# A change to a kernel

A Trainium2 kernel in raw Bass. Each change is traced through the code before it is run; then its result is given, and at the end why.

## The inputs

From the reference program:

~~~python
kernel_name = 'mk_gnn_resnorm_d4_gnn_r8_24d7ff'
~~~

The reference program's inputs, by name, type and shape:

~~~text
x: float32 [512, 512]
src: int32 [16384]
dst: int32 [16384]
edge_attr_4: float32 [16384, 4]
edge_attr_8: float32 [16384, 8]
L0_gnn_W: float32 [8, 64, 512]
L0_gnn_a: float32 [8, 128]
L1_gnn_Wq: float32 [512, 2048]
L1_gnn_bq: float32 [2048]
L1_gnn_Wk: float32 [512, 2048]
L1_gnn_bk: float32 [2048]
L1_gnn_Wv: float32 [512, 2048]
L1_gnn_bv: float32 [2048]
L1_gnn_Wskip: float32 [512, 2048]
L1_gnn_bskip: float32 [2048]
L1_gnn_Wlin: float32 [2048, 512]
L1_gnn_blin: float32 [512]
L1_gnn_gamma: float32 [512]
L1_gnn_beta: float32 [512]
L2_gnn_W_up0: float32 [128, 128]
L2_gnn_W_up1: float32 [128, 128]
L2_gnn_W_mlp1: float32 [8, 64]
L2_gnn_W_mlp2: float32 [64, 64]
L2_gnn_W_mlp3: float32 [64, 64]
L2_gnn_W_mlp4: float32 [64, 512]
L2_gnn_W_out0: float32 [256, 128]
L2_gnn_W_out1: float32 [256, 128]
L3_gnn_W1: float32 [512, 1024]
L3_gnn_att_src1: float32 [4, 256]
L3_gnn_att_dst1: float32 [4, 256]
L3_gnn_b1: float32 [1024]
L3_gnn_W2: float32 [1024, 1024]
L3_gnn_att_src2: float32 [4, 256]
L3_gnn_att_dst2: float32 [4, 256]
L3_gnn_b2: float32 [1024]
L3_gnn_fcW: float32 [1024, 512]
L3_gnn_fcb: float32 [512]
~~~

## The kernel

This version passes the check below. Parts that the changes do not touch are left out, as marked.

~~~python
from contextlib import ExitStack
import concourse.bass as bass
from concourse import mybir
F32 = mybir.dt.float32
F32R = mybir.dt.float32r
BF16 = mybir.dt.bfloat16
F16 = mybir.dt.float16
I32 = mybir.dt.int32
U32 = mybir.dt.uint32
ALU = mybir.AluOpType
ACT = mybir.ActivationFunctionType
AX = mybir.AxisListType
P = 128
N = 512
D = 512
E = 16384
NB = N // P
KB = D // P
ET = E // P
UNIT = 4 * P
NU = E // UNIT + NB - 1
REC = 16
NEG = -1.0e30
# ... lines 24 to 28 left out
MUL = 128
HID = 64
SILU_2MOM = 1.679177
SPLIT_PASSES = ((0, 0), (0, 1), (1, 0))
class Steps:
    def __init__(self, eng, sem, turn=0, per_turn=0):
        self.eng, self.sem, self.base, self.n, self.per_turn = eng, sem, turn * per_turn, 0, per_turn
    def link(self, instruction):
        self.mark(instruction)
        self.wait()
    def mark(self, instruction):
        instruction.then_inc(self.sem, 1)
        self.n += 1
    def wait(self):
        self.eng.wait_ge(self.sem, self.base + self.n)
    def done(self):
        assert self.n == self.per_turn, self.n
def graph_kernel(nc, x, src, dst, ea, ef, w0, a0, wq, bq, wk, bk, wv, bv, wskip, bskip, wlin, blin, gamma, beta,
# ... lines 47 to 49 left out
    with ctx:
        def sem(name):
            return ctx.enter_context(nc.semaphore(name))
        def sb(name, shape, dt=F32, where=ctx):
            return where.enter_context(nc.sbuf_tensor(name, shape, dt))
        ps = [ctx.enter_context(nc.psum_tensor(f"bank{b}", [P, 512], F32)) for b in range(8)]
        records = nc.dram_tensor("records", [(NU + 1) * UNIT, REC], F32)
        xup_dram = nc.dram_tensor("xup_dram", [N, 4 * MUL], F32)
        ident = sb("ident", [P, P])
        ones = sb("ones", [P, P])
        iota = sb("iota", [P, N])
# ... lines 61 to 69 left out
        s_stage = [sem(f"s_stage{b}") for b in range(2)]
        s_wh, s_split = sem("s_wh"), sem("s_split")
        s_b1 = sem("s_load_bias1")
        s_gate_dve, s_gate_pool, s_gate_sp = sem("s_gate_dve"), sem("s_gate_pool"), sem("s_gate_sp")
        def psum4(b):
            return ps[b][:, :].rearrange("p (c n) -> p c n", c=4)
        def layernorm(dve, s, s_var, s_std, src_t, dst_t):
            for c in range(NB):
                s.mark(dve.bn_stats(ln_stat[:, c, :], src_t[:, c, :]))
            s.wait()
            for c in range(NB):
                s.mark(dve.bn_aggr(ln_mv[:, c, :], ln_stat[:, c, :]))
            s.wait()
            dve.tensor_scalar(ln_std[:, :], ln_mv[:, :, 1], EPS, None, ALU.add).then_inc(s_var, 1)
# ... lines 84 to 88 left out
            s.wait()
# ... lines 90 to 93 left out
        wA, wB, wC = ([sb(f"w{n}{part}", [P, KB, D], F32R, lay1) for part in ("_hi", "_lo")] for n in "ABC")
# ... lines 95 to 108 left out
        def split_weights(pool, i, job):
            half, turn = job % 2, i * (3 - job % 2) + job // 2
            w = (wA, wB, wC, wA, wB)[job]
            pool.wait_ge(s_stage[half], turn * 16 + 16)
            pool.sem_inc(s_gate_pool, 1)
            pool.tensor_copy(w[0][:, :, :], stage[:, half, :, :]).then_inc(s_wh, 1)
            pool.wait_ge(s_wh, i * 5 + job + 1)
            pool.sem_inc(s_gate_pool, 1)
            pool.tensor_tensor(w[1][:, :, :], stage[:, half, :, :], w[0][:, :, :].bitcast(F32), ALU.subtract)\
                .then_inc(s_split, 1)
        with ExitStack() as c0:
# ... lines 120 to 160 left out
            s_idx, s_att, s_x, s_w0, s_a0, s_fill = (sem(n) for n in ("s_idx", "s_att", "s_x", "s_w0", "s_a0", "s_fill"))
            s_const, s_ident, s_iota, s_tot, s_off = (sem(n) for n in ("s_const", "s_ident", "s_iota", "s_tot", "s_off"))
            s_loc, s_pos, s_rec, s_cp = (sem(n) for n in ("s_loc", "s_pos", "s_rec", "s_cp"))
            s_sent = [sem(f"s_sent{b}") for b in range(2)]
            s_fillset, s_oh, s_ohfree, s_cnt, s_cs = (sem(n) for n in ("s_fillset", "s_oh", "s_ohfree", "s_cnt", "s_cs"))
            s_t0, s_t0c, s_xh, s_xhc, s_zero = (sem(n) for n in ("s_t0", "s_t0c", "s_xh", "s_xhc", "s_zero"))
            s_mT, s_mTc = sem("s_mT"), sem("s_mTc")
            s_v0, s_diag, s_sjb, s_ts, s_em, s_ex = (sem(n) for n in ("s_v0", "s_diag", "s_sjb", "s_ts", "s_em", "s_ex"))
            s_nm, s_xT, s_xTc, s_o, s_y, s_vl0 = (sem(n) for n in ("s_nm", "s_xT", "s_xTc", "s_o", "s_y", "s_vl0"))
            s_ln0, s_ln0r, s_lnx0, s_xT0, s_xT0c = (sem(n) for n in ("s_ln0", "s_ln0r", "s_lnx0", "s_xT0", "s_xT0c"))
            with nc.Block() as block:
# ... lines 172 to 195 left out
                def _(pool):
                    pool.iota(iota_i[:, :], pattern=[[1, N]], base=0, channel_multiplier=0).then_inc(s_iota, 1)
# ... lines 198 to 209 left out
                    pool.tensor_copy(rec[:, :, 12].bitcast(I32), src_i[:, :]).then_inc(s_rec, 1)
# ... lines 211 to 218 left out
                    def send(i, first):
                        for b in range(2):
                            if not first:
                                pool.wait_ge(s_sent[b], i * 64)
                            pool.tensor_copy(rbuf[:, b, :, :], rec[:, bass.ds(i * 8 + b * 4, 4), :]).then_inc(s_cp, 1)
                            pool.tensor_copy(ibuf[:, b, :], pos_i[:, bass.ds(i * 8 + b * 4, 4)]).then_inc(s_cp, 1)
                            pool.wait_ge(s_cp, i * 4 + b * 2 + 2)
                            pool.sem_inc(s_gate_pool, 1)
# ... lines 227 to 246 left out
                def _(pe):
# ... lines 248 to 272 left out
                    for c in range(NB):
                        pe.matmul(ps[4 + c][:, :], zero_b[:, 0:P], zero_b[:, :], start=True, stop=False,
                                  skip_group_check=True)
# ... lines 276 to 284 left out
                    for c in range(NB):
                        mm = pe.matmul(ps[4 + c][:, :], zero_b[:, 0:P], zero_b[:, :], start=False, stop=True,
                                       skip_group_check=True)
# ... lines 288 to 318 left out
                def _(act):
# ... lines 320 to 322 left out
                    for n in range(2 * KB):
                        act.wait_ge(s_t0, n + 1)
                        t = xT if n < KB else w0T
                        act.activation(t[:, n % KB, :], ps[n % 2][:, :], ACT.Copy).then_inc(s_t0c, 1)
                    for c in range(NB):
                        act.wait_ge(s_xh, c + 1)
                        act.activation(xh[:, c, :], ps[c % 2][:, :], ACT.Copy).then_inc(s_xhc, 1)
                    with act.Fori(0, H0) as h:
                        act.wait_ge(s_sjb, h + 1)
                        def tsum_step(c):
                            act.wait_ge(s_em, h * 4 + c + 1)
                            act.activation(tsum[:, c % 2, :], ps[0][:, :], ACT.Identity,
                                           bias=sij[:, 1, c, bass.ds(h, 1)]).then_inc(s_ts, 1)
# ... lines 336 to 339 left out
                        def evac_step(c):
                            act.wait_ge(s_xT, h * 4 + c + 1)
                            act.wait_ge(s_o, h * 4 + c + 1)
                            act.activation(exT[:, c % 2, :, :].rearrange("p g n -> p (g n)"), ps[2 + c % 2][:, :],
                                           ACT.Copy).then_inc(s_xTc, 1)
# ... lines 345 to 357 left out
                    for k in range(KB):
                        act.wait_ge(s_xT0, k + 1)
                        act.activation(xT[:, k, :], ps[k % 2][:, :], ACT.Copy).then_inc(s_xT0c, 1)
                @block.vector
                def _(dve):
# ... lines 363 to 378 left out
                    s.wait()
# ... lines 380 to 382 left out
                    s.wait()
# ... lines 384 to 395 left out
                    s.wait()
# ... lines 397 to 405 left out
                    with dve.Fori(0, ET // 4) as i:
                        for k in range(4):
# ... lines 408 to 410 left out
                            dve.tensor_scalar(ohs[:, k, :], iota_h[:, :], src_f[:, bass.ds(i * 4 + k, 1)], None,
                                              ALU.is_equal).then_inc(s_oh, 1)
                    dve.wait_ge(s_xhc, NB)
                    dve.wait_ge(s_a0, 32)
                    for c in range(NB):
                        for j in range(2):
                            s.mark(dve.tensor_tensor(prod[:, j, :], xh[:, c, :], a_b[:, j, :, :].rearrange("p h f -> p (h f)"), ALU.mult))
                        s.wait()
# ... lines 419 to 421 left out
                        s.wait()
# ... lines 423 to 425 left out
                    s.wait()
                    for c in range(NB):
                        ins = dve.tensor_scalar(nomask[:, c, :], count[:, c, :], 0.0, NEG, ALU.is_equal, ALU.mult)
                    ins.then_inc(s_cs, 1)
# ... lines 430 to 436 left out
                    with dve.Fori(0, H0) as h:
                        v = Steps(dve, s_vl0, h, 12)
                        dve.wait_ge(s_ts, h * 4 + 4)
                        dve.tensor_tensor(diag[:, :, :], ident[:, None, :].to_broadcast([P, NB, P]),
                                          sij[:, 0, :, bass.ds(h, 1)].to_broadcast([P, NB, P]), ALU.mult).then_inc(s_diag, 1)
                        def score(c):
                            dve.wait_ge(s_ts, h * 4 + c + 5)
                            dve.sem_inc(s_gate_dve, 1)
                            dve.tensor_tensor_reduce(esc[:, c % 2, :], tsum[:, c % 2, :], maskT[:, c, :], 1.0, -3.0e38,
                                                     ALU.mult, ALU.max, emx[:, c % 2:c % 2 + 1]).then_inc(s_em, 1)
# ... lines 447 to 452 left out
                            dve.tensor_scalar(nmx[:, c:c + 1], nmx[:, c:c + 1], -1.0, None, ALU.mult).then_inc(s_nm, 1)
                        def result(c):
# ... lines 455 to 457 left out
                            dve.scalar_tensor_tensor(y0[:, c, bass.ds(h * F0, F0)], ps[4 + c % 2][:, 0:F0],
                                                     rinv[:, c:c + 1], xs[:, c, bass.ds(h * F0, F0)],
                                                     ALU.mult, ALU.add).then_inc(s_y, 1)
# ... lines 461 to 472 left out
        with ExitStack() as c1:
# ... lines 474 to 491 left out
            s_bv, s_bTp, s_bT, s_xs1 = (sem(n) for n in ("s_bv", "s_bTp", "s_bT", "s_xs1"))
            s_full, s_free, s_hi, s_nm1, s_e1, s_c1, s_n1 = (sem(n) for n in ("s_full", "s_free", "s_hi", "s_nm1", "s_e1", "s_c1", "s_n1"))
            s_vt, s_vlo, s_xl, s_d1, s_h1v, s_xlast = (sem(n) for n in ("s_vt", "s_vlo", "s_xl", "s_d1", "s_h1v", "s_xlast"))
            s_ln1a, s_ln1ar, s_ln1b, s_ln1br = (sem(n) for n in ("s_ln1a", "s_ln1ar", "s_ln1b", "s_ln1br"))
# ... lines 496 to 498 left out
            with nc.Block() as block:
# ... lines 500 to 525 left out
                def _(pe):
# ... lines 527 to 536 left out
                    def product(bank, left, lcols, right, start=True, stop=True):
                        for k in range(KB):
                            for n, (a, b) in enumerate(SPLIT_PASSES):
                                mm = pe.matmul(bank, left[a][:, k, lcols], right[b][:, k, :],
                                               start=(start and k == 0 and n == 0),
                                               stop=(stop and k == KB - 1 and n == len(SPLIT_PASSES) - 1),
                                               skip_group_check=True)
# ... lines 544 to 584 left out
                    for c in range(NB):
                        for k in range(KB):
                            for part in range(2):
                                mm = pe.matmul(ps[c][:, k * P:(k + 1) * P], xa_s[part][:, k, c * P:(c + 1) * P], ident_r[:, :],
                                               start=False, stop=(k == KB - 1 and part == 1), skip_group_check=True)
                    mm.then_inc(s_xlast, 1)
                @block.scalar
                def _(act):
                    act.activation(xT_s[0][:, :, :], xT[:, :, :], ACT.Copy).then_inc(s_xs1, 1)
                    act.activation(ident_r[:, :], ident[:, :], ACT.Copy).then_inc(s_bT, 1)
                    act.wait_ge(s_bTp, 1)
                    act.activation(bT[:, :, :].rearrange("p a b -> p (a b)"), ps[4][:, 0:48], ACT.Copy).then_inc(s_bT, 1)
                    act.wait_ge(s_bT, 2)
                    with act.Fori(0, H1) as i:
                        h = act.snap((H1 - 1) - i)
                        for j, (t, base) in enumerate(((q_or_v, GQ), (k_or_p, GK))):
                            for c in range(KB):
                                act.wait_ge(s_full, i * GROUPS + base + c + 2)
                                act.activation(t[0][:, c, :], ps[4 + c][:, :], ACT.Identity,
                                               bias=bT[:, j, bass.ds(h * KB + c, 1)]).then_inc(s_hi, 1)
                        def scaled(c):
                            act.wait_ge(s_c1, i * 4 + c + 3)
                            act.activation(pn1[:, c, :], pc1[:, c % 2, :], ACT.Copy, scale=ri1[:, c:c + 1])\
                               .then_inc(s_n1, 1)
                        for c in range(NB):
                            act.wait_ge(s_nm1, i * 4 + c + 1)
                            act.wait_ge(s_c1, i * 4 + c + 1)
                            act.activation(pr1[:, c % 2, :], sm1[:, c % 2, :], ACT.Exp, bias=nm1[:, c:c + 1],
                                           scale=SCALE1).then_inc(s_e1, 1)
# ... lines 614 to 616 left out
                        for c in range(NB):
                            act.wait_ge(s_vt, i * 4 + c + 1)
                            act.activation(q_or_v[0][:, c, :], vt1[:, c % 2, :], ACT.Copy).then_inc(s_hi, 1)
                        for c in range(NB):
                            act.wait_ge(s_full, i * GROUPS + GT + c + 2)
                            act.activation(k_or_p[0][:, :, c * P:(c + 1) * P], psum4(4 + c), ACT.Copy).then_inc(s_hi, 1)
                        for c in range(KB):
                            act.wait_ge(s_full, i * GROUPS + GA + c + 2)
                            act.activation(xa_s[0][:, c, :], ps[4 + c][:, :], ACT.Identity,
                                           bias=bT[:, 2, bass.ds(h * KB + c, 1)]).then_inc(s_hi, 1)
# ... lines 627 to 629 left out
                def _(dve):
# ... lines 631 to 635 left out
                    dve.tensor_tensor(xT_s[1][:, :, :], xT[:, :, :], xT_s[0][:, :, :].bitcast(F32), ALU.subtract)\
                       .then_inc(s_xs1, 1)
                    dve.wait_ge(s_bT, 2)
                    with dve.Fori(0, H1) as i:
                        h = dve.snap((H1 - 1) - i)
                        v = Steps(dve, s_d1, i, 12)
                        def low(t, base, hi_base, bias):
                            for c in range(KB):
                                dve.wait_ge(s_hi, i * 20 + hi_base + c + 1)
                                dve.sem_inc(s_gate_dve, 1)
                                dve.scalar_tensor_tensor(t[1][:, c, :], ps[4 + c][:, :], bT[:, bias, bass.ds(h * KB + c, 1)],
                                                         t[0][:, c, :].bitcast(F32), ALU.add, ALU.subtract).then_inc(s_free, 1)
                        low(q_or_v, GQ, HQ, 0)
                        low(k_or_p, GK, HK, 1)
                        def score(c):
# ... lines 651 to 653 left out
                            dve.tensor_tensor_reduce(sm1[:, c % 2, :], ps[4 + c][:, :], nomask[:, c, :], 1.0, -3.0e38,
                                                     ALU.add, ALU.max, mx1[:, c:c + 1]).then_inc(s_free, 1)
                            dve.wait_ge(s_free, i * GROUPS + GS + c + 5)
                            dve.tensor_scalar(nm1[:, c:c + 1], mx1[:, c:c + 1], -SCALE1, None, ALU.mult).then_inc(s_nm1, 1)
                        def weigh(c):
# ... lines 659 to 661 left out
                            v.link(dve.tensor_tensor_reduce(pc1[:, c % 2, :], pr1[:, c % 2, :], count[:, c, :], 1.0, 0.0,
                                                            ALU.mult, ALU.add, dn1[:, c:c + 1]))
                            v.link(dve.tensor_scalar(dn1[:, c:c + 1], dn1[:, c:c + 1], 1.0e-30, None, ALU.max))
                            v.link(dve.reciprocal(ri1[:, c:c + 1], dn1[:, c:c + 1]))
# ... lines 666 to 674 left out
                        v.done()
                        dve.wait_ge(s_bv, 16)
                        def v_low(c):
                            dve.wait_ge(s_hi, i * 20 + HV + c + 1)
                            dve.tensor_tensor(q_or_v[1][:, c, :], vt1[:, c % 2, :], q_or_v[0][:, c, :].bitcast(F32),
                                              ALU.subtract).then_inc(s_vlo, 1)
                        for c in range(NB):
# ... lines 682 to 686 left out
                            dve.tensor_tensor(vt1[:, c % 2, :], ps[4 + c][:, :], bvb[:, bass.ds(h, 1), :].rearrange("p a c -> p (a c)"),
                                              ALU.add).then_inc(s_vt, 1)
# ... lines 689 to 692 left out
                        for c in range(NB):
                            dve.wait_ge(s_hi, i * 20 + HT + c + 1)
                            dve.tensor_tensor(k_or_p[1][:, :, c * P:(c + 1) * P], psum4(4 + c),
                                              k_or_p[0][:, :, c * P:(c + 1) * P].bitcast(F32), ALU.subtract).then_inc(s_free, 1)
                        low(xa_s, GA, HA, 2)
                    s = Steps(dve, s_h1v)
                    dve.wait_ge(s_xlast, 1)
                    for c in range(NB):
                        s.mark(dve.tensor_copy(h1[:, c, :], ps[c][:, :]))
                    s.wait()
                    layernorm(dve, s, s_ln1a, s_ln1ar, h1, h1)
                    for c in range(NB):
                        s.mark(dve.tensor_tensor(h1[:, c, :], h1[:, c, :], gamma_b[:, :], ALU.mult))
                    s.wait()
                    for c in range(NB):
                        s.mark(dve.tensor_tensor(h1[:, c, :], h1[:, c, :], beta_b[:, :], ALU.add))
                    s.wait()
                    for c in range(NB):
                        s.mark(dve.tensor_tensor(h1[:, c, :], h1[:, c, :], xs[:, c, :], ALU.add))
                    s.wait()
                    layernorm(dve, s, s_ln1b, s_ln1br, h1, xs)
        lay1.close()
        lay3 = ExitStack()
        w31_sb = sb("w31_sb", [P, KB, W3], F32, lay3)
        w32_sb = sb("w32_sb", [P, W3 // P, W3], F32, lay3)
        fcw_sb = sb("fcw_sb", [P, W3 // P, D], F32, lay3)
        fcb_b = sb("fcb_b", [P, D], F32, lay3)
        b3row = sb("b3row", [W3 // P, 2, P], F32, lay3)
        s_w3 = [sem(f"s_w3_{n}") for n in range(3)]
        s_b3 = sem("s_b3")
        with ExitStack() as c2:
            def t2(name, shape, dt=F32):
                return sb(name, shape, dt, c2)
# ... lines 726 to 733 stand in the diff
            rb = t2("rb", [P, 2, 4, REC])
            sg = t2("sg", [P, 2, 4, 4 * MUL])
# ... lines 736 to 752 stand in the diff
            assert NU == 2 * LOOPS + 1
            with nc.Block() as block:
                @block.sync
                def _(sp):
                    sp.dma_start(wup[:, 0, :], wup0).then_inc(s_w2, 16)
# ... lines 758 to 765 stand in the diff
                        sp.wait_ge(s_msg, u * 4 + 4)
                        sp.sem_inc(s_gate_sp, 1)
                        sp.dma_start(rb[:, b, :, :], records.ap()[bass.ds(u * UNIT, UNIT), :].rearrange("(p t) k -> p t k", p=P))\
                            .then_inc(s_rl[b], 16)
                    load(0, 0)
                    load(1, 1)
                    sp.wait_ge(s_upc, NB)
                    sp.dma_start(xup_dram.ap().rearrange("(c p) d -> p c d", p=P), xup[:, :, :]).then_inc(s_xup, 16)
                    sp.dma_start(w31_sb[:, :, :], w31.rearrange("(k p) c -> p k c", p=P)).then_inc(s_w3[0], 16)
                    sp.dma_start(w32_sb[:, :, :], w32.rearrange("(k p) c -> p k c", p=P)).then_inc(s_w3[1], 16)
                    sp.dma_start(fcw_sb[:, :, :], fcw.rearrange("(k p) c -> p k c", p=P)).then_inc(s_w3[2], 16)
                    sp.dma_start(fcb_b[:, :], fcb.partition_broadcast(P)).then_inc(s_b3, 16)
                    sp.dma_start(b3row[:, 0, :], b31.rearrange("(c p) -> c p", p=P)).then_inc(s_b3, 16)
                    sp.dma_start(b3row[:, 1, :], b32.rearrange("(c p) -> c p", p=P)).then_inc(s_b3, 16)
                    with sp.Fori(0, LOOPS) as j:
                        load(j * 2 + 2, 0)
# ... lines 782 to 804 stand in the diff
                        for c in range(NB):
                            part = xs[:, c, 0:MUL] if m == 0 else xs[:, c, MUL + m - 1:D:3]
                            mm = pe.transpose(ps[m % 2][:, c * P:(c + 1) * P], part, ident[:, :])
                        mm.then_inc(s_uT, 1)
                    pe.wait_ge(s_uTc, 4)
                    for c in range(NB):
                        if c >= 2:
                            pe.wait_ge(s_upc, c - 1)
                        for m in range(4):
                            mm = pe.matmul(ps[2 + c % 2][:, m * MUL:(m + 1) * MUL], uT[:, m, c * P:(c + 1) * P],
                                           wup[:, min(m, 1), :], start=True, stop=True)
                        mm.then_inc(s_up, 1)
                    pe.wait_ge(s_upc, NB)
                    def edge_mlp(u, turn, b, step):
                        if step == 0:
                            pe.wait_ge(s_rl[b], turn * 16 + 16)
# ... lines 821 to 857 stand in the diff
                    weights(0, 0, 0)
# ... lines 859 to 870 stand in the diff
                            pe.wait_ge(s_mT2c, m - 1)
                        for g in range(NB):
                            col = (g * 8 + m) * MUL
                            mm = pe.transpose(ps[4 + m % 2][:, g * P:(g + 1) * P], acc[:, col:col + MUL], ident[:, :])
                        mm.then_inc(s_mT2, 1)
                    pe.wait_ge(s_mT2c, 8)
                    for c in range(NB):
                        if c >= 2:
                            pe.wait_ge(s_o2c, c - 1)
                        for m in range(4):
                            a, b = (0, 1) if m == 0 else (1 + m, 4 + m)
                            for half, blk in enumerate((a, b)):
                                mm = pe.matmul(ps[c % 2][:, m * MUL:(m + 1) * MUL], mT[:, blk, c * P:(c + 1) * P],
                                               wout[:, min(m, 1), half, :], start=(half == 0), stop=(half == 1))
                        mm.then_inc(s_o2, 1)
                @block.scalar
                def _(act):
# ... lines 888 to 911 stand in the diff
                    root(act, s_ln2, s_ln2r)
# ... lines 913 to 945 stand in the diff
                        for half in range(2):
# ... lines 947 to 964 stand in the diff
                        sc2 = 1.0 / (16.0 * 10.0)
                        s.mark(dve.scalar_tensor_tensor(y2[:, c, 0:MUL], ps[c % 2][:, 0:MUL], sc2, xs[:, c, 0:MUL], ALU.mult, ALU.add))
                        dve.scalar_tensor_tensor(y2[:, c, MUL:].rearrange("p (v m) -> p m v", m=3),
                                                 ps[c % 2][:, MUL:].rearrange("p (m v) -> p m v", m=3), sc2,
                                                 xs[:, c, MUL:].rearrange("p (v m) -> p m v", m=3),
                                                 ALU.mult, ALU.add).then_inc(s_o2c, 1)
                    s.wait()
                    dve.wait_ge(s_o2c, NB)
                    layernorm(dve, s, s_ln2, s_ln2r, y2, xs)
        with ExitStack() as c3:
            def t3_(name, shape, dt=F32):
                return sb(name, shape, dt, c3)
            K3 = W3 // P
            FB = F3 // P
            att_b = t3_("att_b", [P, 2, 2, H3, F3])
            b3T = t3_("b3T", [P, 2, K3])
            hs3 = t3_("hs3", [P, NB, W3])
            o3T = [t3_("o3T0", [P, K3, N]), w31_sb[:, :, :].rearrange("p k (a n) -> p (k a) n", n=N)]
            sd3 = t3_("sd3", [P, 2, NB, H3])
            diag3 = t3_("diag3", [P, NB, P])
            ts3, l3, lm3, e3, pc3 = (t3_(n, [P, 2, N]) for n in ("ts3", "l3", "lm3", "e3", "pc3"))
            pn3 = t3_("pn3", [P, NB, N])
            junk3 = pn3[:, :, :].rearrange("p c (a f) -> p (c a) f", f=F3)
            pT3 = t3_("pT3", [P, NB, N])
            mx3, nm3, dn3, ri3 = (t3_(n, [P, 4]) for n in ("mx3", "nm3", "dn3", "ri3"))
            hcur = t3_("hcur", [P, NB, F3])
            y3 = hs3[:, :, 0:D]
            s_att3, s_b3p, s_b3T, s_loops, s_y3, s_out = (sem(n) for n in ("s_att3", "s_b3p", "s_b3T", "s_loops", "s_y3", "s_out"))
            s_ln3, s_ln3r, s_x3, s_x3c, s_v3 = (sem(n) for n in ("s_ln3", "s_ln3r", "s_x3", "s_x3c", "s_v3"))
            q = {n: sem(f"s3_{n}") for n in ("hp", "hc", "dg", "bc", "t", "l", "e", "nm", "c", "n", "p", "pc", "g", "oc",
                                             "cur", "v", "vl")}
            NH = 2 * NB
            def conv_tensor(pe, j, w_sb, kc, in_T):
                for c in range(NB):
                    for half in range(2):
                        n = 2 * c + half
                        if n >= 2 or j:
                            pe.wait_ge(q["hc"], j * NH + n - 1)
                        for k in range(kc):
                            mm = pe.matmul(ps[n % 2][:, :], in_T[:, k, c * P:(c + 1) * P],
                                           w_sb[:, k, half * 512:(half + 1) * 512], start=(k == 0), stop=(k == kc - 1))
                        mm.then_inc(q["hp"], 1)
                with pe.Fori(j * H3, (j + 1) * H3) as t:
# ... lines 1008 to 1026 left out
            def conv_scalar(act, j, out_T):
                for n in range(2 * NB):
                    act.wait_ge(q["hp"], j * NH + n + 1)
                    act.activation(hs3[:, n // 2, (n % 2) * 512:(n % 2 + 1) * 512], ps[n % 2][:, :], ACT.Copy)\
                        .then_inc(q["hc"], 1)
                with act.Fori(j * H3, (j + 1) * H3) as t:
                    h = t - j * H3
                    act.wait_ge(q["bc"], t + 1)
                    def plus(c):
                        act.wait_ge(q["l"], t * 4 + c + 1)
                        act.activation(ts3[:, c % 2, :], ps[2][:, :], ACT.Identity, bias=sd3[:, 1, c, bass.ds(h, 1)])\
# ... lines 1038 to 1042 left out
                    def transposed(c):
                        act.wait_ge(q["p"], t * 4 + c + 5)
                        act.wait_ge(q["g"], t * 2 + 2)
                        act.activation(pT3[:, :, c * P:(c + 1) * P], psum4(4 + c % 2), ACT.Copy).then_inc(q["pc"], 1)
# ... lines 1047 to 1058 left out
                    for f in range(FB):
                        act.wait_ge(q["g"], t * 2 + f + 3)
                        act.activation(out_T[:, bass.ds(h * FB + f, 1), :].rearrange("p a n -> p (a n)"), ps[6 + f][:, :],
                                       ACT.Relu, bias=b3T[:, j, bass.ds(h * FB + f, 1)]).then_inc(q["oc"], 1)
            def conv_pool(pool, j):
                pool.wait_ge(q["hc"], (j + 1) * NH)
                with pool.Fori(j * H3, (j + 1) * H3) as t:
                    h = t - j * H3
                    pool.wait_ge(q["g"], t * 2 + 2)
                    pool.sem_inc(s_gate_pool, 1)
                    pool.tensor_copy(hcur[:, :, :], hs3[:, :, bass.ds(h * F3, F3)]).then_inc(q["cur"], 1)
                    for c in range(NB):
                        pool.wait_ge(q["c"], t * 4 + c + 3)
                        pool.wait_ge(q["p"], t * 4 + c + 1)
                        pool.sem_inc(s_gate_pool, 1)
                        pool.tensor_scalar(pn3[:, c, :], pc3[:, c % 2, :], ri3[:, c:c + 1], 1.0, ALU.mult, ALU.mult)\
                            .then_inc(q["n"], 1)
            def conv_vector(dve, j):
                s = Steps(dve, q["v"], j, NB * 2 * H3)
                for c in range(NB):
                    dve.wait_ge(q["hc"], j * NH + 2 * c + 2)
                    for h in range(H3):
                        for e in range(2):
                            s.mark(dve.tensor_tensor_reduce(junk3[:, 2 * h + e, :], hs3[:, c, h * F3:(h + 1) * F3],
                                                            att_b[:, j, e, h, :], 1.0, 0.0, ALU.mult, ALU.add,
                                                            sd3[:, e, c, h:h + 1]))
                    s.wait()
                with dve.Fori(j * H3, (j + 1) * H3) as t:
                    h = t - j * H3
                    v = Steps(dve, q["vl"], t, 16)
                    dve.wait_ge(q["t"], t * 4 + 4)
                    dve.tensor_tensor(diag3[:, :, :], ident[:, None, :].to_broadcast([P, NB, P]),
                                      sd3[:, 0, :, bass.ds(h, 1)].to_broadcast([P, NB, P]), ALU.mult).then_inc(q["dg"], 1)
                    def score(c):
                        dve.wait_ge(q["t"], t * 4 + c + 5)
                        dve.scalar_tensor_tensor(l3[:, c % 2, :], ts3[:, c % 2, :], 0.2, ts3[:, c % 2, :],
                                                 ALU.mult, ALU.max).then_inc(q["l"], 1)
# ... lines 1096 to 1098 left out
                        v.link(dve.tensor_tensor_reduce(lm3[:, c % 2, :], l3[:, c % 2, :], nomask[:, c, :], 1.0, -3.0e38,
                                                        ALU.add, ALU.max, mx3[:, c:c + 1]))
                        dve.tensor_scalar(nm3[:, c:c + 1], mx3[:, c:c + 1], -1.0, None, ALU.mult).then_inc(q["nm"], 1)
# ... lines 1102 to 1119 left out
            with nc.Block() as block:
# ... lines 1121 to 1159 left out
                def _(act):
                    for k in range(KB):
                        act.wait_ge(s_loops, k + 1)
                        act.activation(xT[:, k, :], ps[k % 2][:, :], ACT.Copy).then_inc(s_x3, 1)
                    act.wait_ge(s_b3p, 1)
                    act.activation(b3T[:, :, :].rearrange("p a b -> p (a b)"), ps[3][:, 0:2 * K3], ACT.Copy).then_inc(s_b3T, 1)
# ... lines 1166 to 1174 left out
                def _(dve):
# ... lines 1176 to 1179 left out
                    s.wait()
                    for c in range(NB):
                        s.mark(dve.tensor_scalar(nomask[:, c, :], count[:, c, :], 0.0, NEG, ALU.is_equal, ALU.mult))
                    s.wait()
# ... lines 1184 to 1193 left out
                    s.wait()
                    for c in range(NB):
                        s.mark(dve.tensor_tensor(y3[:, c, :], y3[:, c, :], xs[:, c, :], ALU.add))
                    s.wait()
# ... lines 1198 to 1222 left out
~~~

## The check

Each version is built for the chip and then run in the instruction-level simulator with its race detector on. The run must end, and the outputs must be finite and agree with the reference within bounds. A version can fail by a data race, a semaphore race, a deadlock, NaN or inf, wrong values, a read of memory that it has not written, or a refusal by the build. The simulator fills memory that was never written with NaN and refuses most reads of bytes that still belong to an earlier tile. The race detector takes semaphore waits and drains, with what follows from them, as order. Queue order serves between TensorE's matmuls and transposes, except in the row-tile case below; on another engine it does not order a compute instruction's write after an earlier compute instruction's read, whatever the distance. It also counts as data races, when nothing orders them, two engines on one PSUM bank and 32-partition quadrant, reads included; two matmuls from different row tiles of one tiling mode into one bank and quadrant; and two Pool instructions in which different Q7 cores both read or both write the same 16 partitions, the cores being counted from each operand's start partition. A wait on an engine's compute instruction covers its earlier compute instructions. Most reads of SBUF or PSUM bytes last written under another tensor's name are refused, padding included.

## Change 1, to the kernel above

~~~diff
--- before.py
+++ after.py
@@ -726,8 +726,9 @@
             wup = t2("wup", [P, 2, MUL])
             wmA = t2("wmA", [8, HID])
             wmB = t2("wmB", [HID, HID])
-            wmC = t2("wmC", [HID, HID])
-            wm4_sb = t2("wm4_sb", [HID, 4 * MUL])
+            wmC = t2("wmC", [HID, 2, HID])
+            wm4_sb = t2("wm4_sb", [P, 4 * MUL])
+            wm4_s = [t2(f"wm4{part}", [P, 4 * MUL], F32R) for part in ("_hi", "_lo")]
             wout = t2("wout", [P, 2, 2, MUL])
             uT = t2("uT", [P, 4, N])
             xup = t2("xup", [P, NB, 4 * MUL])
@@ -736,17 +737,23 @@
             efT = t2("efT", [8, UNIT])
             hA = t2("hA", [HID, UNIT])
             hB = t2("hB", [HID, UNIT])
-            h3 = t2("h3", [HID, 2, UNIT])
+            hC = t2("hC", [P, UNIT])
+            h3 = t2("h3", [P, 2, UNIT], F32R)
             oh = t2("oh", [P, 2, P])
-            msg = t2("msg", [P, 2, 8, MUL])
-            dot = t2("dot", [P, 2, 3, MUL])
+            oh_r = t2("oh_r", [P, 2, P], F32R)
+            msg = t2("msg", [P, 2, 5, MUL])
+            p3f = t2("p3f", [P, 2, 3, MUL])
+            p3_s = [t2(f"p3{part}", [P, 2, 3, MUL], F32R) for part in ("_hi", "_lo")]
+            part4 = t2("part4", [P, 2, 3, MUL])
+            dot = t2("dot", [P, 2, 2, MUL])
             acc = t2("acc", [P, NB * 8 * MUL])
-            mT = t2("mT", [P, 8, N])
-            y2 = t2("y2", [P, NB, D])
+            mT = sg[:, :, :, :].rearrange("p b k d -> p (b k) d")
+            y2 = uT
             s_w2, s_uT, s_uTc, s_up, s_upc, s_xup = (sem(n) for n in ("s_w2", "s_uT", "s_uTc", "s_up", "s_upc", "s_xup"))
             s_rl = [sem(f"s_rl{b}") for b in range(2)]
-            s_sg = [sem(f"s_sg{b}") for b in range(2)]
-            s_m, s_mc, s_w, s_msg, s_sc, s_fl, s_d2, s_d2v = (sem(n) for n in ("s_m", "s_mc", "s_w", "s_msg", "s_sc", "s_fl", "s_d2", "s_d2v"))
+            s_sg = [[sem(f"s_sg{b}{k}") for k in range(4)] for b in range(2)]
+            s_h3, s_part4, s_dot, s_dotp, s_p3, s_p3h, s_p3l = (sem(n) for n in ("s_h3", "s_part4", "s_dot", "s_dotp", "s_p3", "s_p3h", "s_p3l"))
+            s_m, s_mc, s_w, s_msg, s_sc, s_fl, s_d2 = (sem(n) for n in ("s_m", "s_mc", "s_w", "s_msg", "s_sc", "s_fl", "s_d2"))
             s_mT2, s_mT2c, s_o2, s_o2c = (sem(n) for n in ("s_mT2", "s_mT2c", "s_o2", "s_o2c"))
             s_ln2, s_ln2r, s_w4, s_gate_pe = (sem(n) for n in ("s_ln2", "s_ln2r", "s_w4", "s_gate_pe"))
             LOOPS = (NU - 1) // 2
@@ -758,8 +765,9 @@
                     sp.dma_start(wup[:, 1, :], wup1).then_inc(s_w2, 16)
                     sp.dma_start(wmA[:, :], wm1).then_inc(s_w2, 16)
                     sp.dma_start(wmB[:, :], wm2).then_inc(s_w2, 16)
-                    sp.dma_start(wmC[:, :], wm3).then_inc(s_w2, 16)
-                    sp.dma_start(wm4_sb[:, :], wm4).then_inc(s_w2, 16)
+                    for half in range(2):
+                        sp.dma_start(wmC[:, half, :], wm3).then_inc(s_w2, 16)
+                        sp.dma_start(wm4_sb[half * HID:(half + 1) * HID, :], wm4).then_inc(s_w2, 16)
                     for j, w in enumerate((wout0, wout1)):
                         sp.dma_start(wout[:, j, :, :], w.rearrange("(k p) v -> p k v", p=P)).then_inc(s_w2, 16)
                     def load(u, b):
@@ -782,23 +790,47 @@
                         load(j * 2 + 3, 1)
                 @block.gpsimd
                 def _(pool):
-                    def gather(u, turn, b):
-                        pool.wait_ge(s_rl[b], turn * 16 + 16)
-                        pool.sem_inc(s_gate_pool, 1)
+                    def gather(turn, b, k):
+                        if k == 0:
+                            pool.wait_ge(s_rl[b], turn * 16 + 16)
+                            pool.sem_inc(s_gate_pool, 1)
+                        pool.indirect_dma_start(sg[:, b, k, :], None, xup_dram.ap()[:, :],
+                                                bass.IndirectOffsetOnAxis(ap=rb[:, b, k, 12:13].bitcast(I32), axis=0))\
+                            .then_inc(s_sg[b][k], 16)
+                    def dots(u, k):
+                        p, d = part4[:, k % 2, :, :], dot[:, k % 2, :, :]
+                        pool.wait_ge(s_part4, u * 4 + k + 1)
+                        pool.wait_ge(s_msg, u * 4 + k + 7)
+                        pool.tensor_tensor(d[:, 0, :], p[:, 0, :], p[:, 1, :], ALU.add).then_inc(s_dotp, 1)
+                        pool.wait_ge(s_dotp, u * 4 + k + 1)
+                        pool.tensor_tensor(d[:, 1, :], d[:, 0, :], p[:, 2, :], ALU.add).then_inc(s_dot, 1)
+                    def low_h3(u, b):
+                        pool.wait_ge(s_mc, u * 5 + 5)
+                        pool.tensor_tensor(h3[HID:P, b, :], hC[HID:P, :], h3[HID:P, b, :].bitcast(F32), ALU.subtract)\
+                            .then_inc(s_h3, 1)
+                    def unit(u, next_turn, b, more):
                         for k in range(4):
-                            pool.indirect_dma_start(sg[:, b, k, :], None, xup_dram.ap()[:, :],
-                                                    bass.IndirectOffsetOnAxis(ap=rb[:, b, k, 12:13].bitcast(I32), axis=0))\
-                                .then_inc(s_sg[b], 16)
+                            dots(u, k)
+                            if k == 2:
+                                low_h3(u + 1, 1 - b)
+                            if more:
+                                gather(next_turn, 1 - b, k)
+                    low_h3(0, 0)
                     pool.wait_ge(s_xup, 16)
-                    gather(0, 0, 0)
-                    with pool.Fori(0, LOOPS) as j:
-                        gather(j * 2 + 1, j, 1)
-                        gather(j * 2 + 2, j + 1, 0)
-                    pool.wait_ge(s_sg[0], 64 * (LOOPS + 1))
-                    pool.wait_ge(s_sg[1], 64 * LOOPS)
+                    for k in range(4):
+                        gather(0, 0, k)
+                    unit(0, 0, 0, True)
+                    with pool.Fori(0, LOOPS - 1) as j:
+                        unit(j * 2 + 1, j + 1, 1, True)
+                        unit(j * 2 + 2, j + 1, 0, True)
+                    unit(NU - 2, LOOPS, 1, True)
+                    unit(NU - 1, 0, 0, False)
+                    for k in range(4):
+                        pool.wait_ge(s_sg[0][k], 16 * (LOOPS + 1))
+                        pool.wait_ge(s_sg[1][k], 16 * LOOPS)
                 @block.tensor
                 def _(pe):
-                    pe.wait_ge(s_w2, 16 * 8)
+                    pe.wait_ge(s_w2, 16 * 10)
                     for m in range(4):
                         if m >= 2:
                             pe.wait_ge(s_uTc, m - 1)
@@ -821,37 +853,49 @@
                             for k in range(4):
                                 mm = pe.transpose(ps[6][0:8, k * P:(k + 1) * P], rb[:, b, k, 0:8], ident[:, :])
                         else:
-                            pe.wait_ge(s_mc, u * 4 + step)
+                            pe.wait_ge(s_mc, u * 5 + step)
                             pe.sem_inc(s_gate_pe, 1)
-                            w, t = ((wmA, efT), (wmB, hA), (wmC, hB))[step - 1]
-                            mm = pe.matmul(ps[6 + step % 2][0:HID, :], w[:, :], t[:, :], start=True, stop=True)
+                            w, t = ((wmA[:, :], efT), (wmB[:, :], hA), (wmC[:, :, :].rearrange("p a c -> p (a c)"), hB))[step - 1]
+                            mm = pe.matmul(ps[6 + step % 2][0:w.shape[1], :], w, t[:, :], start=True, stop=True)
                         mm.then_inc(s_m, 1)
                     def weights(u, b, k):
                         if k == 0:
-                            pe.wait_ge(s_mc, u * 4 + 4)
+                            pe.wait_ge(s_h3, u + 2)
                         pe.wait_ge(s_msg, u * 4 + k + 7)
-                        pe.matmul(ps[4 + k % 2][:, :], h3[:, b, k * P:(k + 1) * P], wm4_sb[:, :],
-                                  start=True, stop=True).then_inc(s_w, 1)
+                        for part in range(2):
+                            mm = pe.matmul(ps[4 + k % 2][:, :], h3[:, b, k * P:(k + 1) * P], wm4_s[part][:, :],
+                                           start=(part == 0), stop=(part == 1))
+                        mm.then_inc(s_w, 1)
                     def scatter(u, b, k):
                         if k == 0:
                             pe.wait_ge(s_fl, u + 1)
                         pe.wait_ge(s_msg, u * 4 + k + 9)
-                        for half in range(2):
-                            mm = pe.matmul(ps[2 * b + half][:, :], oh[:, k % 2, :],
-                                           msg[:, k % 2, 4 * half:4 * half + 4, :].rearrange("p a v -> p (a v)"),
-                                           start=(k == 0), stop=(k == 3))
+                        pe.matmul(ps[2 * b][:, :], oh[:, k % 2, :], msg[:, k % 2, 0:4, :].rearrange("p a v -> p (a v)"),
+                                  start=(k == 0), stop=(k == 3))
+                        pe.matmul(ps[2 * b + 1][:, 0:MUL], oh[:, k % 2, :], msg[:, k % 2, 4, :],
+                                  start=(k == 0), stop=(k == 3), skip_group_check=True)
+                    def scatter_p3(u, b, k):
+                        pe.wait_ge(s_p3l, u * 4 + k + 1)
+                        for part in range(2):
+                            mm = pe.matmul(ps[2 * b + 1][:, MUL:], oh_r[:, k % 2, :],
+                                           p3_s[part][:, k % 2, :, :].rearrange("p a v -> p (a v)"),
+                                           start=False, stop=(k == 3 and part == 1), skip_group_check=True)
                         mm.then_inc(s_sc, 1)
                     def unit(u, next_turn, b):
                         edge_mlp(u + 1, next_turn, 1 - b, 0)
                         weights(u, b, 1)
+                        edge_mlp(u + 1, next_turn, 1 - b, 1)
                         scatter(u, b, 0)
-                        edge_mlp(u + 1, next_turn, 1 - b, 1)
+                        scatter_p3(u, b, 0)
+                        edge_mlp(u + 1, next_turn, 1 - b, 2)
                         weights(u, b, 2)
-                        edge_mlp(u + 1, next_turn, 1 - b, 2)
                         scatter(u, b, 1)
+                        scatter_p3(u, b, 1)
                         edge_mlp(u + 1, next_turn, 1 - b, 3)
                         weights(u, b, 3)
                         scatter(u, b, 2)
+                        scatter_p3(u, b, 2)
+                        scatter(u, b, 3)
                     pe.wait_ge(s_w4, 1)
                     for step in range(4):
                         edge_mlp(0, 0, 0, step)
@@ -859,12 +903,12 @@
                     unit(0, 0, 0)
                     with pe.Fori(0, LOOPS) as j:
                         weights(j * 2 + 1, 1, 0)
-                        scatter(j * 2, 0, 3)
+                        scatter_p3(j * 2, 0, 3)
                         unit(j * 2 + 1, j + 1, 1)
                         weights(j * 2 + 2, 0, 0)
-                        scatter(j * 2 + 1, 1, 3)
+                        scatter_p3(j * 2 + 1, 1, 3)
                         unit(j * 2 + 2, j + 1, 0)
-                    scatter(NU - 1, 0, 3)
+                    scatter_p3(NU - 1, 0, 3)
                     pe.wait_ge(s_fl, NU + 2)
                     for m in range(8):
                         if m >= 2:
@@ -888,24 +932,61 @@
                     act.sem_inc(s_msg, 8)
                     act.sem_inc(s_sc, 2)
                     act.sem_inc(s_fl, 2)
+                    act.sem_inc(s_h3, 1)
+                    act.sem_inc(s_dot, 2)
                     for m in range(4):
                         act.wait_ge(s_uT, m + 1)
                         act.activation(uT[:, m, :], ps[m % 2][:, :], ACT.Copy).then_inc(s_uTc, 1)
                     for c in range(NB):
                         act.wait_ge(s_up, c + 1)
                         act.activation(xup[:, c, :], ps[2 + c % 2][:, :], ACT.Copy, scale=MUL ** -0.5).then_inc(s_upc, 1)
-                    def edge_mlp(u, b):
-                        act.wait_ge(s_m, u * 4 + 1)
-                        act.activation(efT[:, :], ps[6][0:8, :], ACT.Copy).then_inc(s_mc, 1)
-                        for step, t, scale in ((1, hA[:, :], 8 ** -0.5), (2, hB[:, :], SILU_2MOM * HID ** -0.5),
-                                               (3, h3[:, b, :], SILU_2MOM * HID ** -0.5)):
-                            act.wait_ge(s_m, u * 4 + step + 1)
-                            act.activation(t, ps[6 + step % 2][0:HID, :], ACT.Silu, scale=scale).then_inc(s_mc, 1)
-                    edge_mlp(0, 0)
-                    edge_mlp(1, 1)
-                    with act.Fori(0, LOOPS) as j:
-                        edge_mlp(j * 2 + 2, 0)
-                        edge_mlp(j * 2 + 3, 1)
+                    def edge_mlp(u, b, step):
+                        act.wait_ge(s_m, u * 4 + step + 1)
+                        src_ps = ps[6 + step % 2]
+                        if step == 0:
+                            act.activation(efT[:, :], src_ps[0:8, :], ACT.Copy).then_inc(s_mc, 1)
+                        elif step < 3:
+                            act.activation((hA, hB)[step - 1][:, :], src_ps[0:HID, :], ACT.Silu,
+                                           scale=(8 ** -0.5, SILU_2MOM * HID ** -0.5)[step - 1]).then_inc(s_mc, 1)
+                        else:
+                            act.wait_ge(s_h3, u + 1)
+                            act.activation(hC[:, :], src_ps[:, :], ACT.Silu, scale=SILU_2MOM * HID ** -0.5).then_inc(s_mc, 1)
+                            act.wait_ge(s_mc, u * 5 + 4)
+                            act.activation(h3[:, b, :], hC[:, :], ACT.Copy).then_inc(s_mc, 1)
+                    def products(u, turn, b, k):
+                        act.wait_ge(s_rl[b], turn * 16 + 16)
+                        act.wait_ge(s_sg[b][k], turn * 16 + 16)
+                        act.wait_ge(s_dot, u * 4 + k + 1)
+                        for m in range(3):
+                            ins = act.activation(part4[:, k % 2, m, :], sg[:, b, k, (1 + m) * MUL:(2 + m) * MUL], ACT.Copy,
+                                                 scale=rb[:, b, k, 9 + m:10 + m])
+                        ins.then_inc(s_part4, 1)
+                    def high(u, k):
+                        act.wait_ge(s_p3, u * 4 + k + 1)
+                        act.activation(p3_s[0][:, k % 2, :, :], p3f[:, k % 2, :, :], ACT.Copy).then_inc(s_p3h, 1)
+                    def unit(u, turn, next_turn, b, more):
+                        edge_mlp(u + 1, 1 - b, 0)
+                        products(u, turn, b, 1)
+                        high(u, 0)
+                        edge_mlp(u + 1, 1 - b, 1)
+                        products(u, turn, b, 2)
+                        high(u, 1)
+                        edge_mlp(u + 1, 1 - b, 2)
+                        products(u, turn, b, 3)
+                        high(u, 2)
+                        edge_mlp(u + 1, 1 - b, 3)
+                        if more:
+                            products(u + 1, next_turn, 1 - b, 0)
+                        high(u, 3)
+                    for step in range(4):
+                        edge_mlp(0, 0, step)
+                    products(0, 0, 0, 0)
+                    unit(0, 0, 0, 0, True)
+                    with act.Fori(0, LOOPS - 1) as j:
+                        unit(j * 2 + 1, j, j + 1, 1, True)
+                        unit(j * 2 + 2, j + 1, j + 1, 0, True)
+                    unit(NU - 2, LOOPS - 1, LOOPS, 1, True)
+                    unit(NU - 1, LOOPS, 0, 0, False)
                     for m in range(8):
                         act.wait_ge(s_mT2, m + 1)
                         act.activation(mT[:, m, :], ps[4 + m % 2][:, :], ACT.Copy).then_inc(s_mT2c, 1)
@@ -913,33 +994,35 @@
                 @block.vector
                 def _(dve):
                     s = Steps(dve, s_d2)
-                    dve.wait_ge(s_w2, 16 * 8)
+                    dve.wait_ge(s_w2, 16 * 10)
                     c4 = SILU_2MOM * HID ** -0.5
-                    dve.tensor_scalar(wm4_sb[:, 0:3 * MUL], wm4_sb[:, 0:3 * MUL], c4, None, ALU.mult)
-                    dve.tensor_scalar(wm4_sb[:, 3 * MUL:], wm4_sb[:, 3 * MUL:], c4 * 3.0 ** -0.5, None, ALU.mult).then_inc(s_w4, 1)
+                    s.mark(dve.tensor_scalar(wm4_sb[:, 0:3 * MUL], wm4_sb[:, 0:3 * MUL], c4, None, ALU.mult))
+                    s.link(dve.tensor_scalar(wm4_sb[:, 3 * MUL:], wm4_sb[:, 3 * MUL:], c4 * 3.0 ** -0.5, None, ALU.mult))
+                    s.link(dve.tensor_copy(wm4_s[0][:, :], wm4_sb[:, :]))
+                    dve.tensor_tensor(wm4_s[1][:, :], wm4_sb[:, :], wm4_s[0][:, :].bitcast(F32), ALU.subtract).then_inc(s_w4, 1)
                     s.link(dve.memset(acc[:, :], 0.0))
-                    def messages(v, u, turn, b, k):
+                    def messages(u, turn, b, k):
                         y = [rb[:, b, k, 8 + m:9 + m] for m in range(4)]
                         feat, w, out_ = sg[:, b, k, :], ps[4 + k % 2], msg[:, k % 2, :, :]
                         if k == 0:
                             dve.wait_ge(s_rl[b], turn * 16 + 16)
-                            dve.wait_ge(s_sg[b], turn * 64 + 64)
-                        d = dot[:, k % 2, :, :]
-                        dve.wait_ge(s_msg, u * 4 + k + 7)
-                        v.link(dve.tensor_scalar(d[:, 0, :], feat[:, MUL:2 * MUL], y[1], None, ALU.mult))
-                        v.link(dve.scalar_tensor_tensor(d[:, 1, :], feat[:, 2 * MUL:3 * MUL], y[2], d[:, 0, :], ALU.mult, ALU.add))
-                        v.mark(dve.scalar_tensor_tensor(d[:, 2, :], feat[:, 3 * MUL:4 * MUL], y[3], d[:, 1, :], ALU.mult, ALU.add))
+                        dve.wait_ge(s_sg[b][k], turn * 16 + 16)
                         dve.wait_ge(s_sc, u * 4 + k + 1)
-                        dve.tensor_scalar(oh[:, k % 2, :], iota[:, 0:P], rb[:, b, k, 13:14], None, ALU.is_equal)
                         dve.wait_ge(s_w, u * 4 + k + 1)
+                        dve.scalar_tensor_tensor(p3f[:, k % 2, :, :], w[:, None, 2 * MUL:3 * MUL].to_broadcast([P, 3, MUL]),
+                                                 y[0], feat[:, MUL:].rearrange("p (m v) -> p m v", m=3),
+                                                 ALU.mult, ALU.mult).then_inc(s_p3, 1)
+                        for t in (oh, oh_r):
+                            dve.tensor_scalar(t[:, k % 2, :], iota[:, 0:P], rb[:, b, k, 13:14], None, ALU.is_equal)
                         dve.scalar_tensor_tensor(out_[:, 0, :], w[:, 0:MUL], y[0], feat[:, 0:MUL], ALU.mult, ALU.mult)
                         for m in range(3):
                             dve.scalar_tensor_tensor(out_[:, 2 + m, :], w[:, MUL:2 * MUL], y[1 + m], feat[:, 0:MUL],
                                                      ALU.mult, ALU.mult)
-                        dve.scalar_tensor_tensor(out_[:, 5:8, :], w[:, None, 2 * MUL:3 * MUL].to_broadcast([P, 3, MUL]), y[0],
-                                                 feat[:, MUL:].rearrange("p (m v) -> p m v", m=3), ALU.mult, ALU.mult)
-                        v.wait()
-                        dve.tensor_tensor(out_[:, 1, :], w[:, 3 * MUL:4 * MUL], d[:, 2, :], ALU.mult).then_inc(s_msg, 1)
+                        dve.wait_ge(s_dot, u * 4 + k + 3)
+                        dve.tensor_tensor(out_[:, 1, :], w[:, 3 * MUL:4 * MUL], dot[:, k % 2, 1, :], ALU.mult).then_inc(s_msg, 1)
+                        dve.wait_ge(s_p3h, u * 4 + k + 1)
+                        dve.tensor_tensor(p3_s[1][:, k % 2, :, :], p3f[:, k % 2, :, :], p3_s[0][:, k % 2, :, :].bitcast(F32),
+                                          ALU.subtract).then_inc(s_p3l, 1)
                     def flush(u, b):
                         base = dve.value_load(ubase[0:1, bass.ds(u, 1)], min_val=0, max_val=(NB - 1) * 8 * MUL)
                         dve.wait_ge(s_sc, u * 4 + 4 + 2)
@@ -947,18 +1030,14 @@
                             t = acc[:, bass.ds(base + half * 512, 512)]
                             ins = dve.tensor_tensor(t, ps[2 * b + half][:, :], t, ALU.add)
                         ins.then_inc(s_fl, 1)
-                    v = Steps(dve, s_d2v)
                     for k in range(4):
-                        messages(v, 0, 0, 0, k)
+                        messages(0, 0, 0, k)
                     with dve.Fori(0, LOOPS) as j:
-                        v = Steps(dve, s_d2v, j + 1 - 1, 24)
-                        v.base = v.base + 12
                         for b, u, turn in ((1, j * 2 + 1, j), (0, j * 2 + 2, j + 1)):
                             for k in range(4):
-                                messages(v, u, turn, b, k)
+                                messages(u, turn, b, k)
                                 if k == 0:
                                     flush(u - 1, 1 - b)
-                        v.done()
                     flush(NU - 1, 0)
                     for c in range(NB):
                         dve.wait_ge(s_o2, c + 1)
~~~

### Trace

1. Hunks in order.
- Allocations: `wmC` [64,2,64], `wm4_sb` 128 partitions, new F32R `wm4_s`, `h3`, `oh_r`, `p3_s`; new `hC`, `p3f`, `part4`; `msg` 5 slots, `dot` 2; `mT` a view of `sg`, `y2 = uT`; `s_sg[b][k]`, seven new semaphores, `s_d2v` gone.
- SP: `wm3`, `wm4` loaded twice; `s_w2` gets 10 DMAs.
- Pool: gathers split per k; new `dots`, `low_h3`.
- PE: `s_mc` stride 5; `weights` in two passes; `scatter` and `scatter_p3` share bank `2b+1`; new order.
- ACT: presets `s_h3`=1, `s_dot`=2; `products`, `high`, `hC`/`h3` writes.
- DVE: `wm4` split, `p3f`, `oh_r`, low part of p3; `Steps` on `s_d2v` removed.

2. Constants. NU = 32+3 = 35, LOOPS = 17. DMAs on `s_w2`: 2+1+1+4+2 = 10, matching `16 * 10`. Final Pool waits: buffer 0 gets 1+17 gathers per k, buffer 1 gets 17; both match. The last `low_h3(35, 1)` waits `s_mc` 180 = 36×5, and ACT runs `edge_mlp` for u = 0..35.

3. Space and operands. Growth per partition in bytes: `wmC` 256, `wm4_s` 4096, `hC` 2048, `oh_r` 1024, `p3f` 3072, `p3_s` 6144, `part4` 3072 = 19712. Removed: `msg` 3072, `dot` 1024, `mT` 16384, `y2` 8192 = 28672. The total shrinks. Pool touches only SBUF. `low_h3` has all three operands starting at partition 64, so reading and writing cores coincide. Each DVE instruction has at most one PSUM input.

4. `s_h3`: one increment from ACT, the rest from Pool. Can two increments meet one wait? `low_h3(0)` waits `s_mc` 5, which ACT raises after its preset in the same stream. ACT waits u+1 (low_h3(u-1) done) before overwriting `hC`. PE waits u+2 (low_h3(u)) before reading `h3`. For `s_dot`, Pool increments follow `s_part4` from ACT, also after the preset; `products` n waits n+1, meaning dots(n-2) has read that `part4` slot, and DVE waits n+3 for dots(n). The counts fit.

5. `h3[:, b]` overwrite by ACT for unit u against PE reads for unit u-2. ACT waits `s_m` for PE step 3 of u, issued in PE unit u-1, after all `weights(u-2)`. Covered by that wait.

6. `sg[:, 1-b, k]` overwritten by the gather for unit u+1, issued in Pool `unit(u)` after `dots(u,k)`. Readers are `products(u-1,k)` and `messages(u-1,k)`. `dots(u,k)` waits `s_part4` 4u+k+1, which covers ACT. It waits `s_msg` 4u+k+7; with preset 8, message n brings the value n+9, so this is message n-2, later than n-4. The last `feat` reads precede that increment. The same wait frees the `dot` slot. Does `d[:,0]` collide with dots(n-2)'s second add on Pool? Message n-2 waited `s_dot` n+1, so the chain orders it.

7. `rb[:, b]` reload: `load(u)` waits `s_msg` 4u+4 = message 4u-5, the last of unit u-2. New reader `products(u-2,3)` feeds `dots`, which that message awaited. The gather reading `rb` is covered by DVE's `s_sg[b][k]` wait. PE's transpose of `rb` precedes `weights(u-2,·)`, awaited through `s_w`. `products` has its own `s_rl` wait before reading.

8. `p3f`, `p3_s`, `oh`, `oh_r`, `msg` slots. DVE message n waits `s_sc` n+1; preset 2 makes this `scatter_p3(n-2)`, which waited `s_p3l` n-1, after `s_p3h` and after the subtract that read `p3f`. `scatter(n-2)` is issued before it, so `msg` and `oh` are free. ACT `high(n)` waits `s_p3` n+1, raised after that `s_sc` wait, so `p3_s[0]` is free. `scatter_p3(n)` waits `s_p3l` n+1, which covers the `oh_r` write. Banks 4/5: `weights(n)` waits message n-2, the last PSUM reader; the trailing subtract reads SBUF only.

9. Deadlock? PE unit u: em0, w1, em1, sc0, p3_0, em2, w2, sc1, p3_1, em3, w3, sc2, p3_2, sc3, then w(u+1,0), p3_3.
- p3_0 needs `high(u,0)`; ACT reaches it after its em0 and `products(u,1)` (dots n-2).
- ACT em1 needs PE em1, behind w1, which needs message (u-1,3): available.
- PE em2 follows p3_0 and needs ACT em1; `high(u,1)` needs `s_p3` of message (u,1), needing w1 and p3(u-1,3), both earlier.
- ACT em2 precedes `products(u,3)`; PE em2 needs nothing of it.
- sc2 needs message (u,2), needing `dots(u,2)` and `products(u,2)`, the latter issued before ACT em2.
- Pool `low_h3(u+1)` sits before `dots(u,3)` and needs ACT em3, needing PE em3, after p3_1. sc3 comes later in PE, so it is no cycle.
- ACT `products(u+1,0)` precedes `high(u,3)`; it needs gather (u+1,0), issued after `dots(u,0)`, needing `load(u+1)`. Met.
- DVE (u,3) blocks on `s_p3h`; PE's w(u+1,0) waits on `s_msg` only for message (u,2), and on `s_h3` for `low_h3(u+1)`.
- `flush(u)` follows message (u+1,0): `s_sc` wait is p3(u,2), `s_w` is w(u+1,0), `high(u+1,0)` needs PE em0 of unit u+1, which follows p3_3(u), whose `s_p3l` DVE already gave. `scatter(u,·,0)` waits `s_fl` u+1 = flush(u-2).
No cycle appears. In unit 0, `products(0,0)` waits for gathers needing `s_xup`, raised by SP's DMA after earlier ACT work.

10. Bank `2b+1`. The Trainium skill, "PSUM — Partial Sum Buffer", states that a first matmul clears the written-bits of the whole bank on its quadrants, and a later matmul without the flag overwrites where clear. `scatter(k=0)` starts on columns 0:128 over 128 partitions; `scatter_p3` part 0 overwrites columns 128:512, the rest accumulate. The next start on that bank is two units later, after the flush. Layout 4 | 5:8 equals the old one.

11. Numerics. `wmC` doubled gives 128 output rows, both halves equal. `h3` holds hi in rows 0:64 and, after the in-place subtract, lo in 64:128; against doubled `wm4_s` this gives (hi+lo)·(hi+lo). `dot` sums feat·y1..y3 with `rb` columns 9..11, as before. One-hot values are exact in F32R.

12. `wm4` preparation: `mark`, `link`, `link` order scale, copy and subtract; `s_w4` follows. `Steps` counts its own marks, so later waits adjust.

13. Aliases keep their tensor names. `mT` writes wait `s_mT2`, from PE after `s_fl` NU+2 = flush(34), which follows all messages, their gather waits and, through `s_dot`, all `products`. `y2` over `uT`: DVE waits `s_o2`, after PE's `uT` reads. Shapes [P,8,512] and [P,4,512] match.

14. Forecast. No fault is found on the printed lines. The riskiest new access is the Pool gather overwriting `sg` while ACT and DVE read it, closed by the `s_part4` and `s_msg` waits in `dots`. The Trainium skill does not say how the build treats Pool writing F32R in place; `split_weights` prints a Pool subtract into F32R. A pass is expected.

Verdict before the run: it passes the check (chance of passing: 72 in 100).

### Result

The version failed with a data race.

~~~text
RaceCondition: Serialization hazard (Pool instruction with Q7 core 0 reading SBUF partitions 64-79 then Pool instruction with Q7 core 4 reading SBUF partitions 64-79): the earlier instruction is Pool instruction #250 and engine Pool is only synchronized with Pool instructions through #249 when the current instruction issues; two Q7 cores both reading, or both writing, the same 16 SBUF partitions at the same time can corrupt data and hang the Pool engine (seen on trn2 hardware). Make the Pool engine wait for the earlier instruction's completion before it issues the current one.
Earlier instruction:
I-2289 :  PL TensorTensor wait:S[s_mc]>=5 out=[dt.float32r@h3_set+65536:[[1024, 64], [1, 512]]] in=[dt.float32@hC_set+32768:[[512, 64], [1, 512]], dt.float32@h3_set+65536:[[1024, 64], [1, 512]]] op=AluOpType.subtract  update:S[s_h3]++1
Current instruction:
I-2295 :  PL DMACopy out=[dt.float32@sg_set:[[4096, 128], [1, 512]]] in=[dt.float32@xup_dram_set:[[512, 512], [1, 512]], dt.int32@rb_set+12:[[128, 128], [1, 1]], R[Pool_last_index_2293]] queue=qPoolDynamic mode=Copy oob_is_err=True cce_op=AluOpType.bypass single_packet=False ant_dge_precooked=False  update:S[s_sg00]+=16
~~~

## Trying a fix

The message pairs Pool instruction #250, the subtract of `low_h3`, with a gather. The subtract's operands start at partition 64, so Q7 core 0 reads partitions 64-79. The gather reads `rb` offsets over 128 partitions, so core 4 reads 64-79. In program order `low_h3(0, 0)` precedes `gather(0, 0, 0)`, whose waits on `s_xup` and `s_rl` do not cover #250: Pool is synchronized only through #249. The added `[HID:P]` subtract set this off. The same slip stands in `unit`: `low_h3(u + 1, 1 - b)` follows the 128-partition adds of `dots(u, 2)` and precedes `gather` or `dots(u, 3)`. This repair puts completion waits on both sides. Inside `low_h3` they serve every call: `s_dot` at 2 + 4(u-1) + 3 = 4u+1 before, `s_h3` at u+2 after.

~~~diff
--- before.py
+++ after.py
@@ -807,6 +807,10 @@
                     def low_h3(u, b):
                         pool.wait_ge(s_mc, u * 5 + 5)
+                        pool.wait_ge(s_dot, u * 4 + 1)
+                        pool.sem_inc(s_gate_pool, 1)
                         pool.tensor_tensor(h3[HID:P, b, :], hC[HID:P, :], h3[HID:P, b, :].bitcast(F32), ALU.subtract)\
                             .then_inc(s_h3, 1)
+                        pool.wait_ge(s_h3, u + 2)
+                        pool.sem_inc(s_gate_pool, 1)
                     def unit(u, next_turn, b, more):
                         for k in range(4):
~~~

The wait on `s_dot` orders the last add of `dots(u, 2)`, and with it the earlier Pool work, before the subtract; the wait on `s_h3` orders the subtract before the next gather or add. For unit 0 the `s_dot` preset of 2 satisfies the count of 1. Both waits count work already issued, so no cycle arises. The risks are that the wait on the add may not cover the preceding gather's offset read, and a second fault behind this one. Chance of passing: 75 in 100.

The patched version failed with a data race.

~~~text
RaceCondition: Serialization hazard (Pool instruction with Q7 core 4 reading SBUF partitions 64-79 then Pool instruction with Q7 core 0 reading SBUF partitions 64-79): the earlier instruction completes at semaphore $191 >= 16 and engine Pool has only waited for $191 >= 0 when the current instruction issues; two Q7 cores both reading, or both writing, the same 16 SBUF partitions at the same time can corrupt data and hang the Pool engine (seen on trn2 hardware). Make the Pool engine wait for the earlier instruction's completion before it issues the current one.
Earlier instruction:
[cut]
~~~

### A second try, on top of the first

The first fault is gone: its order, subtract then gather, no longer appears. The patch fell short in the other direction. Now Q7 core 4 reads partitions 64-79 first, core 0 second, and the earlier instruction completes at 16 on a semaphore of which Pool has waited for 0. That fits a gather's `s_sg` increment before the subtract; the instruction lines are cut. Waiting on the last add does not complete a gather, whose completion is its own DMA count. Before `low_h3(u + 1, 1 - b)`, gather 3 of unit u and gathers 0 and 1 of unit u+1 are not waited for. The repair waits for all four of unit u, at turn `next_turn - b`, and those two. The last `unit` call must therefore pass `LOOPS`, since buffer 0 is then in turn 17.

~~~diff
--- before.py
+++ after.py
@@ -817,4 +817,9 @@
                             dots(u, k)
                             if k == 2:
+                                for g in range(4):
+                                    pool.wait_ge(s_sg[b][g], (next_turn - b) * 16 + 16)
+                                if more:
+                                    for g in range(2):
+                                        pool.wait_ge(s_sg[1 - b][g], next_turn * 16 + 16)
                                 low_h3(u + 1, 1 - b)
                             if more:
@@ -829,5 +834,5 @@
                         unit(j * 2 + 2, j + 1, 0, True)
                     unit(NU - 2, LOOPS, 1, True)
-                    unit(NU - 1, 0, 0, False)
+                    unit(NU - 1, LOOPS, 0, False)
                     for k in range(4):
                         pool.wait_ge(s_sg[0][k], 16 * (LOOPS + 1))
~~~

Every gather issued before a subtract is now waited for by its own count, and the `s_h3` wait still covers what follows. Each awaited gather is already issued, so no deadlock is added. The turns check: unit 0 gives 0, unit 33 gives 17 - 1 = 16, unit 34 gives 17. Later gathers on the same semaphores are issued by Pool after these waits. What remains is a further race or wrong values that these stops have hidden. Chance of passing: 77 in 100.

The patched version passed the check.

The pass confirms that waiting on `s_dot`, on the gathers' own `s_sg` counts and on `s_h3` satisfies the check; the patched version was not run on a chip. The patch cures the fault and keeps the change. It gives up the overlap of the next unit's first two gathers with `low_h3`. The second try was wrong that gather 3 of unit u was not waited for: ACT waits for its `s_sg` count in `products(u, 3)`, ahead of `edge_mlp(u + 1, 1 - b, 3)`, whose `s_mc` count `low_h3(u + 1, 1 - b)` awaits. Only gathers 0 and 1 of unit u+1 lacked a wait. The four added waits for unit u repeat an order that `s_part4` (gathers 0 to 2) and `s_mc` (gather 3) already bring. The two added `sem_inc(s_gate_pool, 1)` lines were not tested alone.

## Why change 1 failed

The deciding rule comes from the check: Q7 cores are counted from each operand's start partition, and different cores may not both read or both write the same 16 partitions in two Pool instructions unless a Pool wait or an explicit drain orders the second after the first. Before the change, the printed Pool lines of this block only gathered, with operands from partition 0, so the cores matched and no wait was needed.

The second run adds that a gather is complete only at its own DMA count of 16; a wait on a later Pool add does not supply it.

The message says the overlap can corrupt data and hang Pool on trn2. The Trainium skill, "GPSIMD Engine Reference", agrees that consecutive Pool instructions are no barrier between cores.

The trace in hindsight. Step 3 stopped short at "`low_h3` has all three operands starting at partition 64, so reading and writing cores coincide." That holds inside the instruction, but the rule concerns two Pool instructions. The step never compared `low_h3` with its neighbours. Step 4 listed the waiters on `s_h3` as ACT and PE only, which showed that Pool has no wait on `s_h3` itself. The neighbours before a subtract matter as much as those after it: in `unit`, gathers and adds that start at partition 0 precede `low_h3(u + 1, 1 - b)`, and the patched version had to wait for both kinds. Step 14 therefore named the wrong riskiest access.

To carry over. When a change adds a Pool instruction or moves the start of its operands, count the cores from each operand's start partition and compare them with the Pool instructions before and after it, indirect DMAs reading SBUF indices included. Where different cores read or write the same 16 partitions, look for a Pool wait that follows from the earlier instruction's completion. For a compute instruction a wait on it or on a later Pool compute instruction serves. For an indirect DMA, a Pool wait for its full DMA count serves, or one for another engine that had waited for it; a wait on a later Pool compute instruction's completion does not by itself replace that.
